# A change to a kernel

A Trainium2 kernel in Tile for eight cores. Each change is traced through the code before it is run; then its result is given, and at the end why.

## The inputs

From the reference program:

~~~python
kernel_name = 'mk_xattn_ffn_d1_seqx_r4_1746db'
~~~

The reference program's inputs, by name, type and shape, before any split over the cores:

~~~text
x: bfloat16 [16, 100, 512]
ctx_1024: bfloat16 [16, 361, 256]
L0_xattn_Wq: bfloat16 [512, 2048]
L0_xattn_Wk: bfloat16 [256, 2048]
L0_xattn_Wv: bfloat16 [256, 2048]
L0_xattn_Wo: bfloat16 [2048, 512]
L0_xattn_gq: bfloat16 [128]
L0_xattn_gk: bfloat16 [128]
L0_ffn_w_gate: bfloat16 [2048, 512]
L0_ffn_w_up: bfloat16 [2048, 512]
L0_ffn_w_down: bfloat16 [512, 2048]
~~~

## The kernel

This version passes the check below.

~~~python
import numpy as np
import ml_dtypes
import concourse.bass as bass
import concourse.tile as tile
from concourse import mybir
F32 = mybir.dt.float32
BF = mybir.dt.bfloat16
F16 = mybir.dt.float16
ALU = mybir.AluOpType
ACT = mybir.ActivationFunctionType
AX = mybir.AxisListType
EPS = 1e-5
NB, S, DM = 2, 100, 512
SK, CD = 361, 256
H, D = 16, 128
NCH = 3
CH = (128, 128, 105)
G8 = [list(range(8))]
def input_shard_spec():
    ax = ("core_a", "core_b", "hbm")
    return {
        "x": (ax, None, None),
        "ctx_1024": (ax, None, None),
        "L0_ffn_w_gate": (ax, None),
        "L0_ffn_w_up": (ax, None),
        "L0_ffn_w_down": (None, ax),
    }
def _hadamard(n):
    h = np.ones((1, 1), np.float32)
    while h.shape[0] < n:
        h = np.block([[h, h], [h, -h]])
    return h
def _consts():
    ident = np.eye(128, dtype=np.float32)
    ones = np.ones((128, 128), np.float32)
    bf = ml_dtypes.bfloat16
    small = np.concatenate([ident, ones, _hadamard(128)], axis=1)
    return small.astype(bf)
def kernel(tc, ins, outs):
    nc = tc.nc
    V, A, P, T = nc.vector, nc.scalar, nc.gpsimd, nc.tensor
    x, ctx = ins["x"], ins["ctx_1024"]
    Wq, Wk, Wv, Wo = (ins["L0_xattn_" + n] for n in ("Wq", "Wk", "Wv", "Wo"))
    gq, gk = ins["L0_xattn_gq"], ins["L0_xattn_gk"]
    wg, wu, wd = (ins["L0_ffn_" + n] for n in ("w_gate", "w_up", "w_down"))
    out = outs[0]
    d_small = nc.inline_tensor(_consts(), name="ksmall")
    TK = NB * S
    with (
        tc.sbuf_pool(name="w", bufs=1) as wp,
        tc.sbuf_pool(name="act", bufs=2) as ap,
        tc.sbuf_pool(name="small", bufs=4) as sp,
        tc.psum_pool(name="ps", bufs=2) as pp,
    ):
        def bank(shape, dtype, name):
            return pp.tile(shape, dtype, name=name, tag="p", bufs=6)
        def minibank(shape, dtype, name):
            return pp.tile(shape, dtype, name=name, tag="sm", bufs=2)
        A.preload_act_table_set("natural_log_exp_and_others")
        x_sb = [wp.tile([S, DM], BF, name=f"x{b}") for b in range(NB)]
        ctx_sb = [wp.tile([128, NCH, CD], BF, name=f"ctx{b}") for b in range(NB)]
        small = wp.tile([128, 384], BF, name="small")
        wk_sb = wp.tile([128, 2, 2048], BF, name="wk")
        wq_sb = wp.tile([128, 4, 2048], BF, name="wq")
        wv_sb = wp.tile([128, 2, 2048], BF, name="wv")
        wo_sb = wp.tile([128, 16, DM], BF, name="wo")
        wraw = wp.tile([128, 3, 1024], BF, name="wraw")
        hh = wp.tile([128, 2048], BF, name="hh")
        g2 = wp.tile([128, 2], BF, name="g2")
        def load_w(eng, dst, src, g):
            c = slice(g * 512, (g + 1) * 512)
            eng.dma_start(out=dst[:, :, c], in_=src[:, c].rearrange("(c p) n -> p c n", p=128))
        def load_ctx(eng, b):
            eng.dma_start(out=ctx_sb[b][:, 0:2, :], in_=ctx[b, 0:256, :].rearrange("(c p) d -> p c d", p=128))
            eng.dma_start(out=ctx_sb[b][:105, 2, :], in_=ctx[b, 256:361, :])
        load_ctx(nc.sync, 0)
        nc.scalar.dma_start(out=small[:], in_=d_small[:, :])
        load_w(nc.sync, wk_sb, Wk, 0)
        for b in range(NB):
            nc.scalar.dma_start(out=x_sb[b][:], in_=x[b, :, :])
        load_w(nc.sync, wq_sb, Wq, 0)
        nc.scalar.dma_start(out=g2[:, 0:1], in_=gq.rearrange("(p o) -> p o", o=1))
        nc.scalar.dma_start(out=g2[:, 1:2], in_=gk.rearrange("(p o) -> p o", o=1))
        load_w(nc.sync, wk_sb, Wk, 1)
        nc.sync.dma_start(
            out=wraw[:, 0, :].rearrange("p (c f) -> p c f", c=2), in_=wg.rearrange("(c p) f -> p c f", p=128)
        )
        nc.sync.dma_start(
            out=wraw[:, 1, :].rearrange("p (c f) -> p c f", c=2), in_=wu.rearrange("(c p) f -> p c f", p=128)
        )
        nc.sync.dma_start(
            out=wraw[:, 2, :].rearrange("p (c f) -> p c f", c=4), in_=wd.rearrange("(c p) f -> p c f", p=128)
        )
        load_w(nc.sync, wq_sb, Wq, 1)
        load_w(nc.sync, wk_sb, Wk, 2)
        load_w(nc.sync, wv_sb, Wv, 0)
        load_w(nc.sync, wq_sb, Wq, 2)
        load_w(nc.sync, wk_sb, Wk, 3)
        load_w(nc.sync, wv_sb, Wv, 1)
        load_w(nc.sync, wq_sb, Wq, 3)
        load_ctx(nc.sync, 1)
        for g in range(2, 4):
            load_w(nc.sync, wv_sb, Wv, g)
        nc.sync.dma_start(out=wo_sb[:, 0:8, :], in_=Wo[0:1024, :].rearrange("(c p) n -> p c n", p=128))
        nc.sync.dma_start(out=wo_sb[:, 8:16, :], in_=Wo[1024:2048, :].rearrange("(c p) n -> p c n", p=128))
        ident, ones = small[:, 0:128], small[:, 128:256]
        ceps = wp.tile([128, 1], F32, name="ceps")
        V.memset(ceps[:], EPS)
        c1536 = wp.tile([128, 1], F32, name="c1536")
        V.memset(c1536[:], 1536.0)
        gs = wp.tile([128, 1], F32, name="gs")
        V.scalar_tensor_tensor(
            out=gs[:], in0=g2[:, 0:1], scalar=float(D) ** -0.5, in1=g2[:, 1:2], op0=ALU.mult, op1=ALU.mult
        )
        id16 = wp.tile([128, 128], F16, name="id16")
        V.tensor_copy(id16[:], ident)
        for b in range(4):
            for c in range(4):
                neg = bin(b & c).count("1") % 2
                P.tensor_scalar(
                    hh[:, b * 512 + c * 128 : b * 512 + (c + 1) * 128], small[:, 256:384],
                    -1.0 if neg else 1.0, 0.0, op0=ALU.mult, op1=ALU.add,
                )
        ones32 = wp.tile([128, 128], F32, name="ones32")
        V.memset(ones32[:], 1.0)
        def rsqrt(dst, tmp, src, scale):
            A.activation(tmp, src, ACT.Ln, scale=scale, bias=ceps[: src.shape[0], :])
            return A.activation(dst, tmp, ACT.Exp, scale=-0.5)
        def layernorm(src, dst):
            st = sp.tile([S, 6], F32, name="st")
            V.bn_stats(out=st[:], in_=src)
            mv = sp.tile([S, 2], F32, name="mv")
            V.bn_aggr(out=mv[:], in_=st[:])
            rstd = sp.tile([S, 1], F32, name="rstd")
            rsqrt(rstd[:], rstd[:], mv[:, 1:2], 1.0)
            V.tensor_scalar(dst, src, mv[:, 0:1], rstd[:], op0=ALU.subtract, op1=ALU.mult)
        def transpose_rows(src, dst):
            tp = minibank([128, 4, S], BF, "tpx")
            for c in range(4):
                T.transpose(tp[:, c, :], src[:, c * 128 : (c + 1) * 128], ident[:S, :S])
            V.tensor_copy(dst, tp[:])
        xT = wp.tile([128, 4, TK], BF, name="xT")
        def make_xT():
            for b in range(NB):
                xn = ap.tile([S, DM], BF, name="xn")
                layernorm(x_sb[b][:], xn[:])
                transpose_rows(xn, xT[:, :, b * S : (b + 1) * S])
        ctxT = [wp.tile([128, 2, SK], BF, name=f"ctxT{b}") for b in range(NB)]
        def make_ctxT(b):
            for c in range(2):
                tp = minibank([128, 384], BF, "tpc")
                for k in range(NCH):
                    T.transpose(
                        tp[:, k * 128 : k * 128 + CH[k]], ctx_sb[b][: CH[k], k, c * 128 : (c + 1) * 128],
                        ident[: CH[k], : CH[k]],
                    )
                V.tensor_copy(ctxT[b][:, c, :], tp[:, :SK])
        KW = 4 * SK + 32
        def k_proj(b, g):
            kT = ap.tile([128, KW], BF, name="kT", bufs=3)
            ksq = ap.tile([128, KW], BF, name="ksq")
            P.memset(kT[:, 4 * SK :], 1.0)
            P.memset(ksq[:, 4 * SK :], 1.0)
            for j in range(4):
                h = 4 * g + j
                kp = bank([128, 512], F32, "kp")
                for c in range(2):
                    T.matmul(
                        kp[:, :SK], lhsT=wk_sb[:, c, h * D : (h + 1) * D], rhs=ctxT[b][:, c, :],
                        start=(c == 0), stop=(c == 1),
                    )
                A.copy(kT[:, j * SK : (j + 1) * SK], kp[:, :SK])
            for eng, j0, j1 in ((V, 0, 2), (V, 2, 3), (P, 3, 4)):
                sl = slice(j0 * SK, j1 * SK)
                eng.tensor_tensor(ksq[:, sl], kT[:, sl], kT[:, sl], op=ALU.mult)
            return kT, ksq
        def k_norm(ksq):
            kss = minibank([128, NCH, 4], F32, "kss")
            for j in range(4):
                for k in range(NCH):
                    o = j * SK + k * 128
                    T.matmul(
                        kss[:, k, j : j + 1], lhsT=ksq[:, o : o + 128], rhs=ones[:, 0:1], start=True, stop=True
                    )
            rk = sp.tile([128, NCH, 4], F32, name="rk")
            rkf = rk[:].rearrange("p k h -> p (k h)")
            rsqrt(rkf, rkf, kss[:].rearrange("p k h -> p (k h)"), 1.0 / D)
            return rk
        qT = wp.tile([128, H, TK], BF, name="qT")
        def q_mm(g):
            qraw = ap.tile([128, 4, TK], BF, name="qraw")
            qsq = ap.tile([128, 4, TK], BF, name="qsq")
            for j2 in range(2):
                qp = bank([128, 2, TK], F32, "qp")
                for j in range(2):
                    h = 4 * g + 2 * j2 + j
                    for c in range(4):
                        T.matmul(
                            qp[:, j, :], lhsT=wq_sb[:, c, h * D : (h + 1) * D], rhs=xT[:, c, :],
                            start=(c == 0), stop=(c == 3),
                        )
                V.tensor_copy(qraw[:, 2 * j2 : 2 * j2 + 2, :], qp[:])
            V.tensor_tensor(qsq[:], qraw[:], qraw[:], op=ALU.mult)
            return qraw, qsq
        def q_norm(g, qraw, qsq):
            rqb = ap.tile([128, 4, TK], F32, name="rqb")
            for j2 in range(2):
                hs = slice(2 * j2, 2 * j2 + 2)
                qss = bank([128, 2, TK], F32, "qss")
                T.matmul(qss[:], lhsT=ones, rhs=qsq[:, hs, :], start=True, stop=True)
                rsqrt(rqb[:, hs, :], rqb[:, hs, :], qss[:], 1.0 / D)
                h = 4 * g + 2 * j2
                V.scalar_tensor_tensor(
                    out=qT[:, h : h + 2, :], in0=rqb[:, hs, :], scalar=gs[:], in1=qraw[:, hs, :],
                    op0=ALU.mult, op1=ALU.mult,
                )
        oT = wp.tile([128, H, TK], BF, name="oT")
        last_exp = [None]
        def scores(b, g, kT, rk):
            pT = ap.tile([128, NCH, 4, S], BF, name="pT")
            for k in range(NCH):
                spm = bank([128, 4, S], F32, "spm")
                for j in range(4):
                    o = j * SK + k * 128
                    T.matmul(
                        spm[:, j, :], lhsT=kT[:, o : o + 128], rhs=qT[:, 4 * g + j, b * S : (b + 1) * S],
                        start=True, stop=True,
                    )
                for j in range(4):
                    last_exp[0] = A.activation(pT[:, k, j, :], spm[:, j, :], ACT.Exp, scale=rk[:, k, j : j + 1])
            return pT
        def attn_ctx(b, g, pT):
            pf = pT[:].rearrange("p k h s -> p k (h s)")
            sm = bank([128, 400], F32, "sums")
            for k in range(NCH):
                n = CH[k]
                T.matmul(sm[:], lhsT=ones[:n, :], rhs=pf[:n, k, :], start=(k == 0), stop=(k == NCH - 1))
            rec = ap.tile([128, 400], F32, name="rec")
            A.activation(rec[:], sm[:], ACT.Ln)
            last_exp[0] = A.activation(rec[:], rec[:], ACT.Exp, scale=-1.0)
            asb = ap.tile([128, 2, 400], BF, name="asb")
            for c in range(2):
                apm = bank([128, 400], F32, "apm")
                for k in range(NCH):
                    n = CH[k]
                    T.matmul(
                        apm[:], lhsT=ctx_sb[b][:n, k, c * 128 : (c + 1) * 128], rhs=pf[:n, k, :],
                        start=(k == 0), stop=(k == NCH - 1),
                    )
                V.tensor_copy(asb[:, c, :], apm[:])
            return asb, rec
        def attn_v(b, g, asb, rec):
            opm = bank([128, 4, S], F32, "opm")
            for j in range(4):
                h = 4 * g + j
                for c in range(2):
                    T.matmul(
                        opm[:, j, :], lhsT=wv_sb[:, c, h * D : (h + 1) * D], rhs=asb[:, c, j * S : (j + 1) * S],
                        start=(c == 0), stop=(c == 1),
                    )
            V.tensor_tensor(
                oT[:, 4 * g : 4 * g + 4, b * S : (b + 1) * S], opm[:], rec[:].rearrange("p (h s) -> p h s", h=4),
                op=ALU.mult,
            )
        part = wp.tile([128, 4], F32, name="part")
        part16 = wp.tile([16, 4], F32, name="part16")
        parts = wp.tile([16, 8, 4], F32, name="parts")
        wsc = wp.tile([128, 4], F32, name="wsc")
        wT = wp.tile([128, 2, 1024], BF, name="wT")
        wTd = wp.tile([128, 1024], BF, name="wTd")
        wall = wp.tile([128, 8, 2, 1024], BF, name="wall")
        walld = wp.tile([128, 8, 1024], BF, name="walld")
        def weight_scales():
            V.memset(part[:], 0.0)
            for i in range(3):
                junk = ap.tile([128, 1024], BF, name="junk", tag="z")
                A.activation(junk[:], wraw[:, i, :], ACT.Abs, accum_out=part[:, i : i + 1])
            p16 = minibank([16, 4], F32, "p16")
            T.matmul(p16[:], lhsT=ones32[:, :16], rhs=part[:], start=True, stop=True)
            V.tensor_copy(part16[:], p16[:])
            with tc.collective(replica_groups=G8, shared_outs=[parts[:]], sems=1, stream="w") as cc:
                (rs,) = cc.sems
                inc = cc.remote_dma_broadcast_einops(parts[:], part16[:], remote_sem=rs, repeat="R p f -> S p R f")
                cc.wait_inc(rs, inc, acquire=[parts[:]])
        def weight_thresholds():
            ws = sp.tile([16, 4], F32, name="ws")
            V.tensor_reduce(ws[:], parts[:].rearrange("p r f -> p f r"), axis=AX.X, op=ALU.add)
            wsp = minibank([128, 4], F32, "wsp")
            T.matmul(wsp[:], lhsT=ones32[:16, :], rhs=ws[:], start=True, stop=True)
            V.tensor_scalar(wsc[:], wsp[:], 1.0 / (16 * 2048 * 512), EPS, op0=ALU.mult, op1=ALU.max)
            winv = sp.tile([128, 4], F32, name="winv")
            V.reciprocal(winv[:], wsc[:])
            return winv
        def weight_quant(winv, i):
            if True:
                ta = ap.tile([128, 1024], BF, name="ta", tag="pT")
                V.tensor_scalar(ta[:], wraw[:, i, :], winv[:, i : i + 1], 192.0, op0=ALU.mult, op1=ALU.add)
                V.tensor_scalar(wraw[:, i, :], ta[:], 191.0, 193.0, op0=ALU.max, op1=ALU.min)
                tp = bank([128, 1024], BF, "tpw")
                nc_, nf = (2, 4) if i < 2 else (4, 2)
                for c in range(nc_):
                    for f in range(nf):
                        T.transpose(
                            tp[:, (f * nc_ + c) * 128 : (f * nc_ + c + 1) * 128],
                            wraw[:, i, (c * nf + f) * 128 : (c * nf + f + 1) * 128], ident,
                        )
                V.tensor_scalar(wT[:, i, :] if i < 2 else wTd[:], tp[:], -192.0, None, op0=ALU.add)
        def weight_send(dst, src, stream):
            with tc.collective(replica_groups=G8, shared_outs=[dst], sems=1, stream=stream) as cc:
                (rs,) = cc.sems
                inc = cc.remote_dma_broadcast_einops(dst, src, remote_sem=rs, repeat="R p f -> S p R f")
                cc.wait_inc(rs, inc, acquire=[dst])
        x1 = [wp.tile([S, DM], F32, name=f"x1_{b}") for b in range(NB)]
        xqT = [wp.tile([128, 4, S], BF, name=f"xqT{b}") for b in range(NB)]
        def amax_scales(am, n, name, extra=None):
            r = float(n) ** -0.5
            mm = sp.tile([S, 1], F32, name="mm" + name)
            V.tensor_scalar(mm[:], am[:], r, EPS, op0=ALU.mult, op1=ALU.max)
            rr = sp.tile([S, 1], F32, name="rr" + name)
            V.reciprocal(rr[:], mm[:])
            sc = sp.tile([S, 1], F32, name="sc" + name)
            V.tensor_scalar(sc[:], rr[:], 127.0 * r, None, op0=ALU.mult)
            iv = sp.tile([S, 1], F32, name="iv" + name)
            if extra is None:
                V.tensor_scalar(iv[:], mm[:], 1.0 / 127.0, None, op0=ALU.mult)
            else:
                V.scalar_tensor_tensor(
                    out=iv[:], in0=mm[:], scalar=1.0 / 127.0, in1=extra, op0=ALU.mult, op1=ALU.mult
                )
            return sc, iv
        def out_proj(b):
            yp = bank([S, DM], F32, "yp")
            for h in range(H):
                T.matmul(
                    yp[:], lhsT=oT[:, h, b * S : (b + 1) * S], rhs=wo_sb[:, h, :],
                    start=(h == 0), stop=(h == H - 1),
                )
            V.tensor_tensor(x1[b][:], yp[:], x_sb[b][:], op=ALU.add)
            xn = ap.tile([S, DM], BF, name="xn")
            layernorm(x1[b][:], xn[:])
            return xn
        def hadamard_in(b, xn):
            xnT = ap.tile([128, 4, S], BF, name="xnT")
            transpose_rows(xn, xnT[:])
            fp = bank([S, DM], F32, "fp")
            for c in range(4):
                T.matmul(fp[:], lhsT=xnT[:, c, :], rhs=hh[:, c * 512 : (c + 1) * 512], start=(c == 0), stop=(c == 3))
            am = sp.tile([S, 1], F32, name="am")
            V.tensor_reduce(am[:], fp[:], axis=AX.X, op=ALU.max, apply_absolute_value=True)
            sc, iv = amax_scales(am, 512, "a")
            z1 = ap.tile([S, DM], F16, name="z1", tag="z")
            A.activation(z1[:, 0:256], fp[:, 0:256], ACT.Identity, bias=c1536[:S, :], scale=sc[:])
            V.tensor_scalar(z1[:, 256:512], fp[:, 256:512], sc[:], 1536.0, op0=ALU.mult, op1=ALU.add)
            V.tensor_scalar(z1[:], z1[:], 1408.0, 1663.0, op0=ALU.max, op1=ALU.min)
            xq = ap.tile([S, DM], BF, name="xq")
            V.tensor_scalar(xq[:], z1[:], 1536.0, iv[:], op0=ALU.subtract, op1=ALU.mult)
            return xq
        hB = [wp.tile([128, 2, 8, S], BF, name=f"hB{b}") for b in range(NB)]
        vvs = {}
        def gate_up(b, f, rg):
            if rg == 0:
                vvs[b, f] = ap.tile([128, 8, S], BF, name="vv")
            vv = vvs[b, f]
            if True:
                if True:
                    ps = [bank([128, 4, S], F32, n) for n in ("gp", "up")]
                    for w in range(2):
                        for i in range(4):
                            for c in range(4):
                                o = c * 256 + f * 128
                                T.matmul(
                                    ps[w][:, i, :], lhsT=wall[:, rg * 4 + i, w, o : o + 128], rhs=xqT[b][:, c, :],
                                    start=(c == 0), stop=(c == 3),
                                )
                    sg = ap.tile([128, 4, S], BF, name="sg", tag="asb")
                    si = A.activation(sg[:], ps[0][:], ACT.Silu, scale=wsc[:, 0:1])
                    if last_exp[0] is not None:
                        tc.add_manual_dep(
                            si.ins, last_exp[0].ins.name,
                            mybir.DependencyInfo(mybir.DependencyClass.NoSync, mybir.DependencyReason.DATA),
                            reason="one activation table switch",
                        )
                    hg = ap.tile([128, 4, S], BF, name="hg", tag="rec")
                    V.scalar_tensor_tensor(
                        out=hg[:], in0=ps[1][:], scalar=wsc[:, 1:2], in1=sg[:], op0=ALU.mult, op1=ALU.mult
                    )
                    u = ap.tile([128, 4, S], BF, name="u", tag="qsq")
                    h4 = hg[:].rearrange("p (a e) s -> p a e s", e=2)
                    u4 = u[:].rearrange("p (a e) s -> p a e s", e=2)
                    V.tensor_tensor(u4[:, :, 0, :], h4[:, :, 0, :], h4[:, :, 1, :], op=ALU.add)
                    V.tensor_tensor(u4[:, :, 1, :], h4[:, :, 0, :], h4[:, :, 1, :], op=ALU.subtract)
                    o = rg * 4
                    V.tensor_tensor(vv[:, o : o + 2, :], u[:, 0:2, :], u[:, 2:4, :], op=ALU.add)
                    V.tensor_tensor(vv[:, o + 2 : o + 4, :], u[:, 0:2, :], u[:, 2:4, :], op=ALU.subtract)
            if rg == 1:
                V.tensor_tensor(hB[b][:, f, 0:4, :], vv[:, 0:4, :], vv[:, 4:8, :], op=ALU.add)
                V.tensor_tensor(hB[b][:, f, 4:8, :], vv[:, 0:4, :], vv[:, 4:8, :], op=ALU.subtract)
        fin = [wp.tile([S, DM], BF, name=f"fin{b}") for b in range(NB)]
        recv = [wp.tile([S, 8, DM], BF, name=f"recv{b}", tag=("wq", "wk")[b]) for b in range(NB)]
        def hadamard_mid(b):
            am4 = sp.tile([S, 4], F32, name="am4")
            fps = []
            for a in range(4):
                fp = bank([S, 512], F32, "f2")
                for r in range(2):
                    for f in range(2):
                        T.matmul(
                            fp[:, r * 256 : (r + 1) * 256], lhsT=hB[b][:, f, 2 * a + r, :],
                            rhs=hh[:, f * 512 : f * 512 + 256], start=(f == 0), stop=(f == 1),
                        )
                V.tensor_reduce(am4[:, a : a + 1], fp[:], axis=AX.X, op=ALU.max, apply_absolute_value=True)
                fps.append(fp)
            am = sp.tile([S, 1], F32, name="am")
            V.tensor_reduce(am[:], am4[:], axis=AX.X, op=ALU.max)
            sc, iv = amax_scales(am, 2048, "d", wsc[:S, 2:3])
            z = ap.tile([S, 2048], F16, name="z")
            for a in range(4):
                za = z[:, a * 512 : (a + 1) * 512]
                if a % 2 == 0:
                    A.activation(za, fps[a][:], ACT.Identity, bias=c1536[:S, :], scale=sc[:])
                else:
                    V.tensor_scalar(za, fps[a][:], sc[:], 1536.0, op0=ALU.mult, op1=ALU.add)
                V.tensor_scalar(za, za, 1408.0, 1663.0, op0=ALU.max, op1=ALU.min)
            return z, iv
        def down(b, z, iv):
            qTt = ap.tile([128, 16, S], BF, name="qTt", tag="kT", bufs=3)
            for a in range(4):
                tp = minibank([128, 4, S], F16, "tpz")
                for c in range(4):
                    T.transpose(tp[:, c, :], z[:, a * 512 + c * 128 : a * 512 + (c + 1) * 128], id16[:S, :S])
                V.tensor_scalar(qTt[:, 4 * a : 4 * a + 4, :], tp[:], -1536.0, None, op0=ALU.add)
            for n0, n1 in ((0, 512),) if b == 0 else ((0, 256), (256, 512)):
                dp = bank([S, n1 - n0], F32, "dp")
                for c in range(16):
                    o = (c % 2) * 512
                    T.matmul(
                        dp[:], lhsT=qTt[:, c, :], rhs=walld[:, c // 2, o + n0 : o + n1],
                        start=(c == 0), stop=(c == 15),
                    )
                V.scalar_tensor_tensor(
                    out=fin[b][:, n0:n1], in0=dp[:], scalar=iv[:], in1=x1[b][:, n0:n1], op0=ALU.mult, op1=ALU.add
                )
                dst = recv[b][:, :, n0:n1]
                with tc.collective(replica_groups=G8, shared_outs=[dst], sems=1, stream=f"o{b}{n0}") as cc:
                    (rs,) = cc.sems
                    inc = cc.remote_dma_broadcast_einops(
                        dst, fin[b][:, n0:n1], remote_sem=rs, repeat="R p f -> S p R f"
                    )
                    cc.wait_inc(rs, inc, acquire=[dst])
                nc.sync.dma_start(
                    out=out.rearrange("(r b) s d -> b s r d", b=NB)[b][:, :, n0:n1], in_=dst
                )
        G = [(b, g) for b in range(NB) for g in range(4)]
        with tc.manual_schedule(engines={mybir.EngineType.PE}):
            make_ctxT(0)
            K, R, Q, PT = {}, {}, {}, {}
            K[0] = k_proj(*G[0])
            make_xT()
            Q[0] = q_mm(0)
            R[0] = k_norm(K[0][1])
            K[1] = k_proj(*G[1])
            q_norm(0, *Q[0])
            weight_scales()
            Q[1] = q_mm(1)
            for i in range(8):
                b, g = G[i]
                PT[i] = scores(b, g, K[i][0], R[i])
                if i + 2 < 4:
                    Q[i + 2] = q_mm(i + 2)
                if i + 1 < 4:
                    q_norm(i + 1, *Q[i + 1])
                if i + 1 < 8:
                    R[i + 1] = k_norm(K[i + 1][1])
                if i == 0:
                    winv = weight_thresholds()
                if i >= 1:
                    AR = attn_ctx(*G[i - 1], PT[i - 1])
                if i == 1:
                    weight_quant(winv, 0)
                if i == 2:
                    make_ctxT(1)
                    weight_quant(winv, 1)
                    weight_send(wall[:].rearrange("p r i f -> p r (i f)"), wT[:].rearrange("p i f -> p (i f)"), "w")
                if i == 3:
                    weight_quant(winv, 2)
                    weight_send(walld[:], wTd[:], "wd")
                if i + 2 < 8:
                    K[i + 2] = k_proj(*G[i + 2])
                if i >= 1:
                    attn_v(*G[i - 1], *AR)
                if i == 6:
                    xn0 = out_proj(0)
                if i == 7:
                    xq0 = hadamard_in(0, xn0)
            AR = attn_ctx(*G[7], PT[7])
            transpose_rows(xq0, xqT[0][:])
            gate_up(0, 0, 0)
            attn_v(*G[7], *AR)
            gate_up(0, 0, 1)
            xn1 = out_proj(1)
            gate_up(0, 1, 0)
            xq1 = hadamard_in(1, xn1)
            gate_up(0, 1, 1)
            transpose_rows(xq1, xqT[1][:])
            gate_up(1, 0, 0)
            z0 = hadamard_mid(0)
            gate_up(1, 0, 1)
            gate_up(1, 1, 0)
            gate_up(1, 1, 1)
            z1_ = hadamard_mid(1)
            down(0, *z0)
            down(1, *z1_)
~~~

## The check

Each version is built for the chip and then run in the instruction-level simulator with its race detector on. The run must end, and the outputs must be finite and agree with the reference within bounds. A version can fail by a data race, a semaphore race, a deadlock, NaN or inf, wrong values, a read of memory that it has not written, or a refusal by the build. The simulator fills memory that was never written with NaN and refuses most reads of bytes that still belong to an earlier tile. Tile gives a tile its slot at its first write; tiles of one tag take their slots in the order in which the code first writes them, while other ready work may be reordered; a deadlock over slots is found when the kernel is built.

## Change 1, to the kernel above

~~~diff
--- before.py
+++ after.py
@@ -75,9 +75,9 @@
             eng.dma_start(out=ctx_sb[b][:105, 2, :], in_=ctx[b, 256:361, :])
         load_ctx(nc.sync, 0)
         nc.scalar.dma_start(out=small[:], in_=d_small[:, :])
-        load_w(nc.sync, wk_sb, Wk, 0)
         for b in range(NB):
             nc.scalar.dma_start(out=x_sb[b][:], in_=x[b, :, :])
+        load_w(nc.sync, wk_sb, Wk, 0)
         load_w(nc.sync, wq_sb, Wq, 0)
         nc.scalar.dma_start(out=g2[:, 0:1], in_=gq.rearrange("(p o) -> p o", o=1))
         nc.scalar.dma_start(out=g2[:, 1:2], in_=gk.rearrange("(p o) -> p o", o=1))
@@ -104,6 +104,8 @@
         nc.sync.dma_start(out=wo_sb[:, 0:8, :], in_=Wo[0:1024, :].rearrange("(c p) n -> p c n", p=128))
         nc.sync.dma_start(out=wo_sb[:, 8:16, :], in_=Wo[1024:2048, :].rearrange("(c p) n -> p c n", p=128))
         ident, ones = small[:, 0:128], small[:, 128:256]
+        nhalf = wp.tile([128, 1], F32, name="nhalf")
+        P.memset(nhalf[:], -0.5)
         ceps = wp.tile([128, 1], F32, name="ceps")
         V.memset(ceps[:], EPS)
         c1536 = wp.tile([128, 1], F32, name="c1536")
@@ -126,13 +128,17 @@
         def rsqrt(dst, tmp, src, scale):
             A.activation(tmp, src, ACT.Ln, scale=scale, bias=ceps[: src.shape[0], :])
             return A.activation(dst, tmp, ACT.Exp, scale=-0.5)
-        def layernorm(src, dst):
+        def layernorm(src, dst, pool):
             st = sp.tile([S, 6], F32, name="st")
             V.bn_stats(out=st[:], in_=src)
             mv = sp.tile([S, 2], F32, name="mv")
             V.bn_aggr(out=mv[:], in_=st[:])
             rstd = sp.tile([S, 1], F32, name="rstd")
-            rsqrt(rstd[:], rstd[:], mv[:, 1:2], 1.0)
+            if pool:
+                V.tensor_scalar(rstd[:], mv[:, 1:2], EPS, None, op0=ALU.add)
+                P.tensor_tensor(rstd[:], rstd[:], nhalf[:S, :], op=ALU.pow)
+            else:
+                rsqrt(rstd[:], rstd[:], mv[:, 1:2], 1.0)
             V.tensor_scalar(dst, src, mv[:, 0:1], rstd[:], op0=ALU.subtract, op1=ALU.mult)
         def transpose_rows(src, dst):
             tp = minibank([128, 4, S], BF, "tpx")
@@ -143,7 +149,7 @@
         def make_xT():
             for b in range(NB):
                 xn = ap.tile([S, DM], BF, name="xn")
-                layernorm(x_sb[b][:], xn[:])
+                layernorm(x_sb[b][:], xn[:], False)
                 transpose_rows(xn, xT[:, :, b * S : (b + 1) * S])
         ctxT = [wp.tile([128, 2, SK], BF, name=f"ctxT{b}") for b in range(NB)]
         def make_ctxT(b):
@@ -169,7 +175,11 @@
                         kp[:, :SK], lhsT=wk_sb[:, c, h * D : (h + 1) * D], rhs=ctxT[b][:, c, :],
                         start=(c == 0), stop=(c == 1),
                     )
-                A.copy(kT[:, j * SK : (j + 1) * SK], kp[:, :SK])
+                dst = kT[:, j * SK : (j + 1) * SK]
+                if j < 3:
+                    A.copy(dst, kp[:, :SK])
+                else:
+                    V.tensor_copy(dst, kp[:, :SK])
             for eng, j0, j1 in ((V, 0, 2), (V, 2, 3), (P, 3, 4)):
                 sl = slice(j0 * SK, j1 * SK)
                 eng.tensor_tensor(ksq[:, sl], kT[:, sl], kT[:, sl], op=ALU.mult)
@@ -226,8 +236,17 @@
                         spm[:, j, :], lhsT=kT[:, o : o + 128], rhs=qT[:, 4 * g + j, b * S : (b + 1) * S],
                         start=True, stop=True,
                     )
-                for j in range(4):
-                    last_exp[0] = A.activation(pT[:, k, j, :], spm[:, j, :], ACT.Exp, scale=rk[:, k, j : j + 1])
+                if k == 0:
+                    t = ap.tile([128, 4, S], F32, name="t", tag="rqb")
+                    V.tensor_tensor(
+                        t[:], spm[:], rk[:, k, :].unsqueeze(2).to_broadcast([128, 4, S]), op=ALU.mult
+                    )
+                    last_exp[0] = A.activation(pT[:, k, :, :], t[:], ACT.Exp)
+                else:
+                    for j in range(4):
+                        last_exp[0] = A.activation(
+                            pT[:, k, j, :], spm[:, j, :], ACT.Exp, scale=rk[:, k, j : j + 1]
+                        )
             return pT
         def attn_ctx(b, g, pT):
             pf = pT[:].rearrange("p k h s -> p k (h s)")
@@ -293,9 +312,11 @@
             return winv
         def weight_quant(winv, i):
             if True:
-                ta = ap.tile([128, 1024], BF, name="ta", tag="pT")
-                V.tensor_scalar(ta[:], wraw[:, i, :], winv[:, i : i + 1], 192.0, op0=ALU.mult, op1=ALU.add)
-                V.tensor_scalar(wraw[:, i, :], ta[:], 191.0, 193.0, op0=ALU.max, op1=ALU.min)
+                ta = ap.tile([128, 1024], BF, name="ta", tag="z")
+                P.tensor_scalar(ta[:], wraw[:, i, :], winv[:, i : i + 1], 192.0, op0=ALU.mult, op1=ALU.add)
+                P.tensor_scalar(wraw[:, i, :], ta[:], 191.0, 193.0, op0=ALU.max, op1=ALU.min)
+        def weight_transpose(i):
+            if True:
                 tp = bank([128, 1024], BF, "tpw")
                 nc_, nf = (2, 4) if i < 2 else (4, 2)
                 for c in range(nc_):
@@ -337,7 +358,7 @@
                 )
             V.tensor_tensor(x1[b][:], yp[:], x_sb[b][:], op=ALU.add)
             xn = ap.tile([S, DM], BF, name="xn")
-            layernorm(x1[b][:], xn[:])
+            layernorm(x1[b][:], xn[:], True)
             return xn
         def hadamard_in(b, xn):
             xnT = ap.tile([128, 4, S], BF, name="xnT")
@@ -381,9 +402,9 @@
                             reason="one activation table switch",
                         )
                     hg = ap.tile([128, 4, S], BF, name="hg", tag="rec")
-                    V.scalar_tensor_tensor(
-                        out=hg[:], in0=ps[1][:], scalar=wsc[:, 1:2], in1=sg[:], op0=ALU.mult, op1=ALU.mult
-                    )
+                    ug = ap.tile([128, 4, S], BF, name="ug", tag="xnT")
+                    A.activation(ug[:], ps[1][:], ACT.Copy, scale=wsc[:, 1:2])
+                    V.tensor_tensor(hg[:], ug[:], sg[:], op=ALU.mult)
                     u = ap.tile([128, 4, S], BF, name="u", tag="qsq")
                     h4 = hg[:].rearrange("p (a e) s -> p a e s", e=2)
                     u4 = u[:].rearrange("p (a e) s -> p a e s", e=2)
@@ -413,10 +434,12 @@
             am = sp.tile([S, 1], F32, name="am")
             V.tensor_reduce(am[:], am4[:], axis=AX.X, op=ALU.max)
             sc, iv = amax_scales(am, 2048, "d", wsc[:S, 2:3])
+            return fps, sc, iv
+        def quant_mid(b, fps, sc, iv):
             z = ap.tile([S, 2048], F16, name="z")
             for a in range(4):
                 za = z[:, a * 512 : (a + 1) * 512]
-                if a % 2 == 0:
+                if b == 0 or a % 2 == 0:
                     A.activation(za, fps[a][:], ACT.Identity, bias=c1536[:S, :], scale=sc[:])
                 else:
                     V.tensor_scalar(za, fps[a][:], sc[:], 1536.0, op0=ALU.mult, op1=ALU.add)
@@ -469,29 +492,30 @@
                     Q[i + 2] = q_mm(i + 2)
                 if i + 1 < 4:
                     q_norm(i + 1, *Q[i + 1])
+                if i >= 1:
+                    AR = attn_ctx(*G[i - 1], PT[i - 1])
                 if i + 1 < 8:
                     R[i + 1] = k_norm(K[i + 1][1])
-                if i == 0:
+                if i == 1:
                     winv = weight_thresholds()
-                if i >= 1:
-                    AR = attn_ctx(*G[i - 1], PT[i - 1])
-                if i == 1:
-                    weight_quant(winv, 0)
+                    for w in range(3):
+                        weight_quant(winv, w)
                 if i == 2:
                     make_ctxT(1)
-                    weight_quant(winv, 1)
+                if 2 <= i < 5:
+                    weight_transpose(i - 2)
+                if i == 3:
                     weight_send(wall[:].rearrange("p r i f -> p r (i f)"), wT[:].rearrange("p i f -> p (i f)"), "w")
-                if i == 3:
-                    weight_quant(winv, 2)
+                if i == 4:
                     weight_send(walld[:], wTd[:], "wd")
                 if i + 2 < 8:
                     K[i + 2] = k_proj(*G[i + 2])
-                if i >= 1:
-                    attn_v(*G[i - 1], *AR)
                 if i == 6:
                     xn0 = out_proj(0)
                 if i == 7:
                     xq0 = hadamard_in(0, xn0)
+                if i >= 1:
+                    attn_v(*G[i - 1], *AR)
             AR = attn_ctx(*G[7], PT[7])
             transpose_rows(xq0, xqT[0][:])
             gate_up(0, 0, 0)
@@ -499,14 +523,16 @@
             gate_up(0, 0, 1)
             xn1 = out_proj(1)
             gate_up(0, 1, 0)
+            gate_up(0, 1, 1)
             xq1 = hadamard_in(1, xn1)
-            gate_up(0, 1, 1)
+            f0 = hadamard_mid(0)
             transpose_rows(xq1, xqT[1][:])
             gate_up(1, 0, 0)
-            z0 = hadamard_mid(0)
+            z0 = quant_mid(0, *f0)
             gate_up(1, 0, 1)
             gate_up(1, 1, 0)
             gate_up(1, 1, 1)
-            z1_ = hadamard_mid(1)
+            f1 = hadamard_mid(1)
+            z1_ = quant_mid(1, *f1)
             down(0, *z0)
             down(1, *z1_)
~~~

### Trace

1. The hunks in order.
 - `load_w(nc.sync, wk_sb, Wk, 0)` moves below the `x_sb` loads, which go out on another queue.
 - New `nhalf` [128,1] F32, filled by `P.memset`.
 - `layernorm` gains `pool`: add EPS on V, then `pow` on P with `nhalf[:S, :]`. It is False in `make_xT` and True in `out_proj`.
 - `k_proj`: head j=3 is evacuated by V.
 - `scores`: at k=0, V multiplies `spm` by broadcast `rk` into `t` (tag "rqb"), followed by one Exp.
 - `weight_quant` moves to P, with `ta` on tag "z"; the PE part becomes `weight_transpose`.
 - `gate_up`: new `ug` (tag "xnT") by an ACT Copy, then an SBUF product.
 - `hadamard_mid` is split; `quant_mid` runs all four on A for b=0.
 - Main loop: `attn_ctx` goes before `k_norm`, thresholds move to i=1, transposes to i=2..4, sends to i=3 and 4, and `attn_v` goes after `out_proj`/`hadamard_in`.
 - Tail: `hadamard_in(1)`, `hadamard_mid(0)` and `quant_mid(0)` are reordered.

2. Loads. The sync queue still carries ctx0, wk0, wq0 in that sequence, and the x loads write other tiles. Consumers wait through tile dependencies, so nothing changes in content.

3. Does the SBUF space still hold? Only `nhalf` grows it, but the total is near the limit, so it is added with 32-byte rounding.
 - Pool "w": x 2048, ctx 3072, small 768, wk 8192, wq 16384, wv 8192, wo 16384, wraw 6144, hh 4096, g2/ceps/c1536/gs/nhalf 160, id16 256, ones32 512, xT 1600, ctxT 2944, qT 6400, oT 6400, part/part16/parts/wsc 224, wT 4096, wTd 2048, wall 32768, walld 16384, x1 4096, xqT 1600, hB 6400, fin 2048. That is 153216. `recv` takes 8192 inside wq and wk.
 - Pool "act": xn 2048, kT 3×3200=9600 (qTt is the larger), ksq 5952, qraw 3200, qsq 3200, rqb 6400, pT 4800, rec 3200, asb 3200, z 8192, xnT 1600, xq 2048, vv 3200. That is 56640.
 - Pool "small": fifteen tags of 128 plus rk 256 make 2176.
 - The sum is 212032. The Trainium skill's SBUF page gives about 208 KiB usable, which is 212992; 960 bytes remain. `ta` needs 2048 of a 4096 slot, `t` 1600 of 3200, and `ug` 800 of 800.

4. The Pool `pow`. `V.tensor_scalar(rstd[:], mv[:, 1:2], EPS, None, op0=ALU.add)` writes rstd first, then P reads it together with `nhalf[:S, :]`, which `P.memset(nhalf[:], -0.5)` wrote near the start. Both operands are [100,1] in SBUF. The value is (var+eps)^-0.5, the same as exp(-0.5·ln(var+eps)); var+eps is positive, so no NaN. Each P lane reads its own partition, and Tile supplies the waits. Whether the builder accepts `pow` on this engine is not shown in the printed lines and the Trainium skill does not say; this remains a residual risk.

5. `k_proj`, j=3. V reads `kp[:, :361]` from PSUM and writes columns 1083..1443 of kT in SBUF. P then squares that slice from SBUF, so P never touches PSUM. The padding from 1444 on is still memset to 1.0; the last window, j=3, k=2, is 1339..1466, inside KW=1476.

6. `scores`, k=0. In0 is `spm` (PSUM) and in1 is `rk[:, 0, :]` broadcast over S (SBUF): one PSUM tensor input, within the VectorE limit. The shapes are all [128,4,100]. `t` is F32, and `pT[:, 0, :, :]` receives exp(t), the same value as the per-head scale form. All 128 rows of chunk 0 are valid keys.
 Slots of "rqb" (two): rqb0, t0, rqb1, t1, rqb2, t2, rqb3, t3, ... For t1 at i=1, one slot must be free: t0's Exp reads only t0, already ready. For rqb1, rqb0's readers are the V products of q_norm(0), which precede scores(0). No cycle forms.

7. `last_exp` is overwritten at k=1,2 and then by `attn_ctx`. When the first `gate_up` runs it names the G[7] reciprocal Exp, issued earlier in code. That Exp needs nothing from `gate_up`, so the NoSync edge has no cycle.

8. Weights. At i=1 `winv` is made after `attn_ctx(G[0])`, then three quantizations on P. `parts` was filled by the collective issued in `weight_scales`; wsp takes an "sm" slot, read by one V op. "z" sequence: junk×3, ta×3, z1(0), z1(1), z(0), z(1). Each ta is freed by the P clamp right after it. z(0) takes z1(0)'s slot and z(1) z1(1)'s, freed by the xq writes.
 Does P block on winv in a way that PE needs first? P's later work is ksq of K[3]; PE reads that at i=2, while the wsp matmul stands earlier in PE order. Closed by the sequence at i=1.

9. Transposes: i=2 does weight 0, i=3 weight 1, i=4 weight 2. The send of `wT` at i=3 follows `weight_transpose(1)` in the same trip, so both halves are written; `wTd` is written at i=4 before its send. `wall` is first read after the loop. `ident` slices and `tpw` (2 KiB BF, one bank) are unchanged.

10. Loop order. At i=6, `out_proj(0)` reads oT heads 0..15 for b=0; `attn_v(G[3])` wrote the last at i=4. At i=7, `hadamard_in(0)` precedes `attn_v(G[6])`, which uses AR from that same trip, before the reassignment after the loop. `k_norm(K[i+1])` still precedes `k_proj(i+2)`, so two ksq slots suffice. `make_ctxT(1)` at i=2 precedes `K[4]`.

11. `gate_up`. Copy with `scale=wsc[:, 1:2]` is a per-partition pointer scale, allowed by ACTIVATE; the Copy filler is in every set. `ug` adds one bf16 rounding, small beside the bf16 already in sg and hg. The xnT slots rotate: `ug` is freed by the hg product and xnT by the fp matmuls. For rec/hg, hg(0,0,0) takes rec(G6)'s slot, freed by `attn_v(G[6])`; hg(0,0,1) takes rec(G7)'s, freed by `attn_v(G[7])`, called just before.

12. PSUM at the tail. `hadamard_in(1)` holds one "p" bank, and `hadamard_mid(0)` takes four, kept until `quant_mid(0)`. `gate_up(1,0,0)` then needs two: 4+2=6. The fp of `hadamard_in(1)` must be free, and its readers produce z1, needing nothing later; xqT[1] depends on them too. `quant_mid(0)` then frees four before `gate_up(1,0,1)`. `hadamard_mid(0)` needs hB[0] with f=1, written by `gate_up(0,1,1)`, which now precedes it. `quant_mid(1)` directly follows its own `hadamard_mid(1)`, before any `dp`.

13. Weighing. No step yields a certain fault. The riskiest new access is the four held f2 banks across `gate_up(1,0,0)`, closed by `bufs=6` and by `z0 = quant_mid(0, *f0)` before the next pair. The remaining doubts are `pow` on P and 960 bytes of space. The forecast is that the version passes.

Verdict before the run: it passes the check (chance of passing: 82 in 100).

### Result

The version passed the check.

## Why change 1 passed

A near version was refused by the build:

~~~text
ValueError: Not enough space for pool "act" with 60.4375 kb per partition, max_allocated=0 in MemoryType.SB. There was 58.21875 kb per partition left
Pool allocated at kernel.py:63
~~~

From that version to this one:

~~~diff
--- before.py
+++ after.py
@@ -238,5 +238,5 @@
                     )
                 if k == 0:
-                    t = ap.tile([128, 4, S], F32, name="t")
+                    t = ap.tile([128, 4, S], F32, name="t", tag="rqb")
                     V.tensor_tensor(
                         t[:], spm[:], rk[:, k, :].unsqueeze(2).to_broadcast([128, 4, S]), op=ALU.mult
@@ -313,5 +313,5 @@
         def weight_quant(winv, i):
             if True:
-                ta = ap.tile([128, 1024], BF, name="ta", tag="xn")
+                ta = ap.tile([128, 1024], BF, name="ta", tag="z")
                 P.tensor_scalar(ta[:], wraw[:, i, :], winv[:, i : i + 1], 192.0, op0=ALU.mult, op1=ALU.add)
                 P.tensor_scalar(wraw[:, i, :], ta[:], 191.0, 193.0, op0=ALU.max, op1=ALU.min)
~~~

The place where it could most easily have broken is SBUF space, because the change adds `t`, `ug` and `nhalf` to a nearly full memory and moves `ta` off the tag "pT". The rule comes from the language's pool behaviour and the builder's message: tiles of one tag share `bufs` slots, each as large as the largest tile, and the pool must fit in what is left.

The near version gave `t` its own name and put `ta` on "xn". `t` is 4·100·4 = 1600 bytes, so two slots cost 3200. `ta` is 2048 bytes against 1024 for `xn`, so two slots grow by 2048. Together that is 5248 bytes, or 5.125 KB. Its "act" pool was 60.4375 KB (61888 bytes) with 58.21875 KB (59616 bytes) left: 2272 too many.

Here `tag="rqb"` puts `t` in a 3200-byte slot, and `tag="z"` puts `ta` in a 4096-byte slot. "act" becomes 56640 bytes, which fits. Either saving alone is 3200 or 2048; the second alone would not cover 2272.

Sharing adds slot order, and it closes: `t`'s only reader is the Exp right after it, and each `ta` is read by the P clamp right after it.

The trace in hindsight. The forecast was right. Step 3 decided it: its 56640 bytes for "act" agrees exactly with the message (61888 − 5248).

Step 3 is false in "960 bytes remain". The message gives 59616 bytes left for "act"; 59616 − 56640 − 2176 for "small" leaves 800, if "small" is taken after "act" as the code lists them. Its sum for "w" recounts to 153216, so the message implies 212832 usable bytes, 160 below the skill page's approximate 208 KiB (212992).

The result settles both doubts of step 13 for build and simulator: `pow` on P and the space. Step 13 named the held f2 banks as the riskiest access; the near run points to space instead. On a chip: not run.

To carry over. When a change adds a tile to a nearly full SBUF pool, compare its bytes with the slot of the tag it takes: a new tag or a tag with smaller tiles grows the pool by `bufs` times the difference. Then check that the previous holder of that slot is released without needing the new tile.
